# A change to a kernel

A Trainium2 kernel in raw Bass. Each change is traced through the code before it is run; then its result is given, and at the end why.

## The inputs

From the reference program:

~~~python
kernel_name = 'mk_seq_preln_d2_jaxref_r8_2b0eb3'
~~~

The reference program's inputs, by name, type and shape:

~~~text
L0_attn_x: float32 [4, 1024, 128]
L0_attn_ln1_g: float32 [128]
L0_attn_ln1_b: float32 [128]
L0_attn_Wq: float32 [128, 1024]
L0_attn_bq: float32 [1024]
L0_attn_Wk: float32 [128, 1024]
L0_attn_bk: float32 [1024]
L0_attn_Wv: float32 [128, 1024]
L0_attn_bv: float32 [1024]
L0_attn_Wg: float32 [128, 1024]
L0_attn_bg: float32 [1024]
L0_attn_decay_logit: float32 [16]
L0_attn_Wo: float32 [1024, 128]
L0_attn_bo: float32 [128]
L0_attn_ln2_g: float32 [128]
L0_attn_ln2_b: float32 [128]
L0_attn_W1: float32 [128, 512]
L0_attn_b1: float32 [512]
L0_attn_W2: float32 [512, 128]
L0_attn_b2: float32 [128]
L0_ffn_Wg: float32 [128, 16]
L0_ffn_bg: float32 [16]
L0_ffn_bias: float32 [16]
L0_ffn_W1: float32 [16, 128, 256]
L0_ffn_b1: float32 [16, 256]
L0_ffn_W2: float32 [16, 256, 128]
L0_ffn_b2: float32 [16, 128]
L1_attn_Wq: float32 [128, 128]
L1_attn_bq: float32 [128]
L1_attn_Wk: float32 [128, 128]
L1_attn_bk: float32 [128]
L1_attn_Wv: float32 [128, 128]
L1_attn_bv: float32 [128]
L1_attn_Wo: float32 [128, 128]
L1_attn_bo: float32 [128]
L1_ffn_Wq: float32 [128, 128]
L1_ffn_bq: float32 [128]
L1_ffn_Wk: float32 [128, 128]
L1_ffn_bk: float32 [128]
L1_ffn_Wv: float32 [128, 128]
L1_ffn_bv: float32 [128]
L1_ffn_Wo: float32 [128, 128]
L1_ffn_bo: float32 [128]
L1_ffn_Wg: float32 [128, 8]
L1_ffn_bg: float32 [8]
L1_ffn_W1: float32 [8, 128, 512]
L1_ffn_b1: float32 [8, 512]
L1_ffn_W2: float32 [8, 512, 128]
L1_ffn_b2: float32 [8, 128]
L1_ffn_g1: float32 [128]
L1_ffn_be1: float32 [128]
L1_ffn_g2: float32 [128]
L1_ffn_be2: float32 [128]
~~~

## The kernel

This version passes the check below. Parts that the changes do not touch are left out, as marked.

~~~python
import numpy as np
import concourse.bass as bass
from concourse import mybir
from contextlib import ExitStack, contextmanager
F32 = mybir.dt.float32
F32R = mybir.dt.float32r
U32 = mybir.dt.uint32
ALU = mybir.AluOpType
ACT = mybir.ActivationFunctionType
AX = mybir.AxisListType
B, L, D = 4, 1024, 128
P = 128
NT = L // P
HALF = 512
NH = L // HALF
TPH = HALF // P
# ... lines 17 to 19 left out
GH = 4
NG = HEADS // GH
GR = GH * DH
VW = 32
# ... lines 24 to 27 left out
                ("att0_bq", 1), ("att0_bk", 1), ("att0_bqr", 1), ("att0_bkr", 1),
                ("att1_bq", 1), ("att1_bk", 1), ("att1_bqr", 1), ("att1_bkr", 1), ("head_mask", GH)):
    COLS[name] = (at, at + n)
    at += n
NCOLS = at
ROWS = {name: i for i, name in enumerate(("bo", "b2", "att0_bv", "att0_bo", "att1_bv", "att1_bo",
# ... lines 34 to 42 stand in the diff
@contextmanager
def stage(nc, *names):
    with ExitStack() as ctx:
        sems = [ctx.enter_context(nc.semaphore(n)) for n in names]
        with nc.Block() as block:
            yield (block, *sems)
        for s in sems:
            nc.gpsimd.sem_clear(s)
        nc.all_engine_barrier()
def chain(eng, sem):
    done = [0]
    def link(ins):
        done[0] += 1
# ... lines 56 to 64 stand in the diff
            for i in range(NT):
                last = dve.bn_stats(t["stats"][:, i, :], src[:, i, :])
            link(last)
            for i in range(NT):
                last = dve.bn_aggr(t["mv"][:, i, :], t["stats"][:, i, :])
            link(last)
            dve.tensor_scalar(t["var"][:, :], t["mv"][:, :, 1], EPS, None, ALU.add).then_inc(var_ready, 1)
            dve.wait_ge(std_ready, 1)
# ... lines 73 to 77 left out
            for i in range(NT):
                last = dve.tensor_scalar(dst[:, i, :], src[:, i, :], t["mv"][:, i, 0:1], t["rstd"][:, i:i + 1],
                                         ALU.subtract, ALU.mult)
                if row_gain is None:
                    last.then_inc(tile_ready, 1)
            if row_gain is not None:
# ... lines 84 to 93 stand in the diff
            act.activation(t["std"][:, :], t["var"][:, :], ACT.Sqrt).then_inc(std_ready, 1)
            if dst_t is None:
                return
            for h in range(NH):
                act.wait_ge(turned, TPH * (h + 1))
                out, bank = dst_t[:, h * HALF:(h + 1) * HALF], t["psum"][:, h, :]
                if gain is None:
                    act.activation(out, bank, ACT.Copy)
                else:
                    act.activation(out, bank, ACT.Identity, scale=gain, bias=shift)
        @block.tensor
        def _(pe):
            if dst_t is None:
                return
            for i in range(NT):
                pe.wait_ge(tile_ready, i + 1)
                pe.transpose(t["psum"][:, i // TPH, (i % TPH) * P:(i % TPH + 1) * P], dst[:, i, :],
                             t["ident"][:, :]).then_inc(turned, 1)
def recurrence(nc, t, w):
    units = [(c, h) for c in range(CH) for h in range(NH)]
    NB, LAG, BANKS = 3, 2, 6
    psum, col, y_t = t["psum"], t["col"], t["y_t"]
    with stage(nc, "proj_done", "act_used", "dve_used", "scanned", "gated", "out_done", "x_added") as \
            (block, proj_done, act_used, dve_used, scanned, gated, out_done, x_added):
        @block.tensor
        def _(pe):
# ... lines 120 to 128 left out
            def output(u):
                c, h = units[u]
                pe.wait_ge(gated, u + 1)
                for i in range(TPH):
                    last = pe.matmul(psum[:, BANKS + h, i * P:(i + 1) * P], t["gated"][:, u % NB, i * P:(i + 1) * P],
# ... lines 134 to 143 left out
        def _(act):
            for u, (c, h) in enumerate(units):
                act.wait_ge(proj_done, 4 * u + 1)
                if u >= 2:
                    act.wait_ge(dve_used, 2 * (u - 2) + 1)
                act.activation(t["v"][:, u % 2, :], psum[:, 4 * u % BANKS, :], ACT.Identity,
                               bias=col("bv", c)).then_inc(act_used, 1)
                act.wait_ge(proj_done, 4 * u + 3)
                if u >= 2:
                    act.wait_ge(dve_used, 2 * (u - 2) + 2)
                act.activation(t["g"][:, u % 2, :], psum[:, (4 * u + 2) % BANKS, :], ACT.Sigmoid,
                               bias=col("bg", c)).then_inc(act_used, 1)
# ... lines 156 to 181 left out
        def _(pool):
            pool.tensor_tensor(t["x2"][:, :, :], t["xn"][:, :, :], t["row"]("bo"), ALU.add).then_inc(x_added, 1)
            for u in range(len(units)):
                pool.wait_ge(scanned, u + 1)
                pool.wait_ge(dve_used, 2 * u + 2)
                if u >= NB:
                    pool.wait_ge(out_done, u - NB + 1)
                pool.tensor_tensor(t["gated"][:, u % NB, :], t["state"][:, u % 2, :], t["qg"][:, u % 2, :],
                                   ALU.mult).then_inc(gated, 1)
def feed_forward(nc, t, w):
    psum, col = t["psum"], t["col"]
    with stage(nc, "hidden", "gelued", "out_done", "x_step") as (block, hidden, gelued, out_done, x_step):
        @block.tensor
        def _(pe):
# ... lines 196 to 202 left out
            for i in range(NT):
                for f in range(FF):
                    last = pe.matmul(psum[:, 6 + i // TPH, (i % TPH) * P:(i % TPH + 1) * P],
# ... lines 206 to 209 left out
        def _(act):
            for n in range(FF * NH):
                f, h = n // NH, n % NH
                act.wait_ge(hidden, n + 1)
                act.activation(t["ffh"][:, f, h * HALF:(h + 1) * HALF], psum[:, n % 6, :], ACT.Gelu,
                               bias=col("b1", f)).then_inc(gelued, 1)
        @block.gpsimd
        def _(pool):
            link = chain(pool, x_step)
            link(pool.tensor_tensor(t["x"](), t["x"](), t["x2"][:, :, :], ALU.add))
            link(pool.tensor_tensor(t["x"](), t["x"](), t["row"]("b2"), ALU.add))
        @block.vector
        def _(dve):
            dve.wait_ge(x_step, 2)
            for h in range(NH):
                dve.wait_ge(out_done, TPH * (h + 1))
                s = slice(h * TPH, (h + 1) * TPH)
                dve.tensor_tensor(t["x"](h * TPH, TPH), psum[:, 6 + h, :].rearrange("p (a d) -> p a d", d=D),
                                  t["x"](h * TPH, TPH), ALU.add)
def pick_two(dve, link, t, layer, E, to_exp, exped):
    lg, mx, ix, sel, wt, tmp = (t[k] for k in ("lg", "mx8", "ix8", "sel", "wt", "tmp2"))
# ... lines 231 to 238 left out
    for i in range(B * NT):
        last = dve.max(mx[:, i, :], lg[:, i, :])
    link(last)
    for i in range(B * NT):
        last = dve.max_index(ix[:, i, :], mx[:, i, :], lg[:, i, :])
# ... lines 244 to 255 left out
def route(nc, t, layer, E, tiles):
    psum, T, TE = t["psum"], B * NT, B * NT * E
    lg, sel, oh0, oh1, both, pos, cnt, upto = (t[k] for k in ("lg", "sel", "oh0", "oh1", "both", "pos", "cnt", "upto"))
    per, end, base = t["per"], t["end"], t["base"]
    L3 = [P, T, E]
    iota = t["iota"]
    with stage(nc, "step", "to_exp", "exped", "both_ready", "counted") as \
            (block, step, to_exp, exped, both_ready, counted):
        @block.scalar
        def _(act):
            act.wait_ge(to_exp, 1)
            if layer:
                act.activation(lg[:, :, :], lg[:, :, :], ACT.Exp).then_inc(exped, 1)
            else:
                act.activation(t["tmp2"][:, :, 1], t["tmp2"][:, :, 0], ACT.Exp).then_inc(exped, 1)
        @block.tensor
        def _(pe):
            pe.wait_ge(both_ready, 1)
            both_flat = both[:, :, :].rearrange("p t e -> p (t e)")
            pe.matmul(psum[:, 0, 0:TE], t["before"][:, :], both_flat, start=True, stop=True)
            pe.matmul(psum[:, 1, 0:TE], t["ones"][:, :], both_flat, start=True, stop=True).then_inc(counted, 1)
        @block.vector
        def _(dve):
# ... lines 279 to 284 left out
            dve.sem_inc(both_ready, 1)
            dve.wait_ge(counted, 1)
            link(dve.tensor_copy(cnt[:, :, :], psum[:, 1, 0:TE].rearrange("p (t e) -> p e t", e=E)))
            link(dve.tensor_tensor_scan(upto[:, :, :].rearrange("p e t -> p (e t)"), t["keep"][:, 0:TE],
                                        cnt[:, :, :].rearrange("p e t -> p (e t)"), 0.0, ALU.mult, ALU.add))
# ... lines 290 to 293 left out
            link(dve.tensor_tensor_scan(end[:, 0:E], t["ones"][:, 0:E], per[:, 0:E], 0.0, ALU.mult, ALU.add))
            link(dve.tensor_tensor(base[:, 0:E], end[:, 0:E], per[:, 0:E], ALU.subtract))
            link(dve.tensor_scalar(base[:, 0:E], base[:, 0:E], float(P), None, ALU.mult))
            link(dve.tensor_tensor(pos[:, :, :], psum[:, 0, 0:TE].rearrange("p (t e) -> p t e", e=E),
                                   cnt[:, :, :].rearrange("p e t -> p t e"), ALU.add))
            link(dve.tensor_tensor(pos[:, :, :], pos[:, :, :], base[:, 0:E].unsqueeze(1).to_broadcast(L3), ALU.add))
            dve.tensor_tensor(oh0[:, :, :], oh0[:, :, :], pos[:, :, :], ALU.mult)
# ... lines 301 to 361 stand in the diff
            def up(i):
                pe.wait_ge(x_ready, i + 1)
                pe.wait_ge(staged, i + 1)
                if i >= 2:
                    pe.wait_ge(activated, F * (i - 1))
                for f in range(F):
                    last = pe.matmul(psum[:, 2 + i % 2, f * P:(f + 1) * P],
                                     t["stage"][:, i % NST, W1 + f * P:W1 + (f + 1) * P], t["x_t"][:, i % 2, :],
                                     start=True, stop=True)
                last.then_inc(hidden, 1)
            def down(i):
                pe.wait_ge(activated, F * (i + 1))
                if i >= 2:
                    pe.wait_ge(y_ready, i - 1)
                for f in range(F):
                    last = pe.matmul(psum[:, 4 + i % 2, 0:P], t["hid"][:, i % 2, f, :],
                                     t["stage"][:, i % NST, W2 + f * P:W2 + (f + 1) * P],
                                     start=(f == 0), stop=(f == F - 1))
                last.then_inc(y_done, 1)
# ... lines 381 to 388 left out
        def _(act):
            for i in range(KT):
                act.wait_ge(hidden, i + 1)
                if i >= 2:
                    act.wait_ge(y_done, i - 1)
                for f in range(F):
                    act.activation(t["hid"][:, i % 2, f, :], psum[:, 2 + i % 2, f * P:(f + 1) * P], func,
                                   bias=t["stage"][:, i % NST, B1 + f:B1 + f + 1]).then_inc(activated, 1)
        @block.vector
        def _(dve):
            def x_copy(i):
                dve.wait_ge(turned, i + 1)
                if i >= 2:
                    dve.wait_ge(hidden, i - 1)
                dve.tensor_copy(t["x_t"][:, i % 2, :], psum[:, i % 2, 0:P]).then_inc(x_ready, 1)
# ... lines 404 to 435 stand in the diff
            for i in range(NT):
# ... lines 437 to 445 stand in the diff
                last = pe.matmul(t["psum"][:, 0, i * E:(i + 1) * E], t["y_t"][:, i * P:(i + 1) * P],
                                 w.gate[layer][:, 0:E], start=True, stop=True)
            last.then_inc(done, 1)
        @block.vector
        def _(dve):
            v = t["lg"][:, bass.ds(b * NT, NT), :]
            dve.wait_ge(done, 1)
            dve.tensor_tensor(v, t["psum"][:, 0, 0:NT * E].rearrange("p (t e) -> p t e", e=E),
                              t["grow"](f"moe{layer}_bg", E), ALU.add).then_inc(step, 1)
# ... lines 455 to 476 stand in the diff
                sp.wait_ge(low, NH * (k + 1))
                sp.dma_start(t["parts"][bass.ds(b, 1), 2 * k + 1, :, :], a[lo][:, :].bitcast(F32)).then_inc(stored, 16)
            sp.wait_ge(stored, 64)
        @block.tensor
        def _(pe):
            for n, (k, h) in enumerate(jobs):
                if n >= 2:
                    pe.wait_ge(rot_used, n - 1)
                for i, m in enumerate(((wq, wqr), (wk, wkr))[k]):
                    pe.matmul(psum[:, 2 * (n % 2) + i, :], m, t["y_t"][:, h * HALF:(h + 1) * HALF],
                              start=True, stop=True).then_inc(proj_done, 1)
            for i in range(NT):
                last = pe.matmul(psum[:, 4 + i // TPH, (i % TPH) * P:(i % TPH + 1) * P], t["y_t"][:, i * P:(i + 1) * P],
                                 wv, start=True, stop=True)
                if i % TPH == TPH - 1:
                    last.then_inc(v_done, 1)
        @block.vector
        def _(dve):
            def take_low(n):
                k, h = jobs[n]
                s = slice(h * HALF, (h + 1) * HALF)
                hi, lo = ((a["qh"], a["ql"]), (a["kh"], a["kl"]))[k]
# ... lines 499 to 501 left out
            for n, (k, h) in enumerate(jobs):
                s = slice(h * HALF, (h + 1) * HALF)
                name = "qk"[k]
                dve.wait_ge(proj_done, 2 * n + 1)
                if n >= 2:
                    dve.wait_ge(summed, n - 1)
                    dve.wait_ge(low, n - 1)
                dve.scalar_tensor_tensor(a["ra"][:, n % 2, :], psum[:, 2 * (n % 2), :], col(f"att{layer}_b{name}"),
                                         t["cos"][:, s], ALU.add, ALU.mult).then_inc(rot_a, 1)
                dve.wait_ge(proj_done, 2 * n + 2)
                dve.scalar_tensor_tensor(a["rb"][:, n % 2, :], psum[:, 2 * (n % 2) + 1, :],
                                         col(f"att{layer}_b{name}r"), t["sin"][:, s],
                                         ALU.add, ALU.mult).then_inc(rot_used, 1)
                dve.wait_ge(rot_a, n + 1)
                dve.wait_ge(rot_used, n + 1)
                dve.tensor_tensor(a["rot"][:, n % 2, :], a["ra"][:, n % 2, :], a["rb"][:, n % 2, :],
                                  ALU.add).then_inc(summed, 1)
                if n:
                    take_low(n - 1)
            take_low(len(jobs) - 1)
            for h in range(NH):
                dve.wait_ge(v_done, h + 1)
                bias = t["rows"][:, ROWS[f"att{layer}_bv"]:ROWS[f"att{layer}_bv"] + 1, :].to_broadcast([P, TPH, D])
                dve.tensor_tensor(t["v_all"][:, bass.ds(b * NT + h * TPH, TPH), :],
# ... lines 526 to 532 stand in the diff
        def _(act):
            for n, (k, h) in enumerate(jobs):
                s = slice(h * HALF, (h + 1) * HALF)
                act.wait_ge(summed, n + 1)
                act.activation((a["qh"], a["kh"])[k][:, s], a["rot"][:, n % 2, :], ACT.Copy).then_inc(high, 1)
# ... lines 538 to 541 left out
M_BANK, NM = 3, 3
O_BANK = 6
def load_group(sp, t, a, b, g, place, sem):
    r = slice(g * GR, (g + 1) * GR)
    for i, (q, k) in enumerate(((0, 2), (0, 3), (1, 2))):
        rows = slice(i * GR, (i + 1) * GR)
        sp.dma_start(a["qs"][rows, g, :].bitcast(F32), t["parts"][bass.ds(b, 1), q, r, :]).then_inc(sem, 16)
        sp.dma_start(a["kf"][rows, place, :].bitcast(F32), t["parts"][bass.ds(b, 1), k, r, :]).then_inc(sem, 16)
def mask_group(pool, t, a, g, place, masked):
    for j in range(GH):
        pool.tensor_scalar(a["kp"][:, g, j, :], a["kf"][:, place, :].bitcast(F32),
                           t["col"]("head_mask", j), 1.0, ALU.mult, ALU.mult).then_inc(masked, 1)
# ... lines 554 to 557 left out
def attention_start(nc, t, a):
    psum = t["psum"]
    with stage(nc, "loaded0", "loaded1", "loaded2", "cleared", "masked", "filled", "used") as \
            (block, loaded0, loaded1, loaded2, cleared, masked, filled, used):
        loaded = (loaded0, loaded1, loaded2)
        @block.sync
        def _(sp):
            for g in range(3):
                if g >= NKF:
                    sp.wait_ge(masked, GH * (g - NKF + 1))
                load_group(sp, t, a, 0, g, g % NKF, loaded[g])
        @block.gpsimd
        def _(pool):
            link = chain(pool, cleared)
            link(pool.memset(a["v"][:, :, :, DH:DH + 1], 1.0))
            link(pool.memset(a["v"][:, :, :, DH + 1:VW], 0.0))
            for n in range(NKF):
                link(pool.memset(a["kf"][3 * GR:P, n, :].bitcast(F32), 1.0))
            for g in range(NG):
                link(pool.memset(a["qs"][3 * GR:P, g, :].bitcast(F32), 0.0))
            for g in range(3):
                pool.wait_ge(loaded[g], 96)
                mask_group(pool, t, a, g, g % NKF, masked)
        @block.tensor
        def _(pe):
            pe.wait_ge(loaded[0], 96)
            pe.wait_ge(cleared, 2 + NKF + NG)
            for n in range(UN * NH):
                u, h = divmod(n, NH)
                if u % NT == 0 and h == 0:
                    pe.wait_ge(masked, u // NT + 1)
                if n >= NM:
                    pe.wait_ge(used, n - NM + 1)
                score_for_maximum(pe, a, psum[:, M_BANK + n % NM, :], 0, u, h).then_inc(filled, 1)
        @block.vector
        def _(dve):
            for n in range(UN * NH):
                dve.wait_ge(filled, n + 1)
                dve.tensor_reduce(a["mh"][:, n // NH, n % NH:n % NH + 1], psum[:, M_BANK + n % NM, :],
                                  AX.X, ALU.max).then_inc(used, 1)
            dve.wait_ge(used, UN * NH)
            dve.tensor_reduce(a["mx"][:, 0, :], a["mh"][:, :, :], AX.X, ALU.max)
def attention(nc, t, w, layer, a, b):
    psum = t["psum"]
# ... lines 602 to 614 left out
    with stage(nc, "loaded0", "loaded1", "loaded2", "loaded3", "cleared", "masked", "v_set", "filled", "used",
# ... lines 616 to 619 left out
        loaded = (loaded0, loaded1, loaded2, loaded3)
        ahead = [(b, NG - 1)] + [((b + 1) % B, g) for g in range(NG - 1)]
        @block.sync
        def _(sp):
            for m, (seq, g) in enumerate(ahead):
                if m:
                    sp.wait_ge(scored, NH * UN * m)
                if m >= NKF:
                    sp.wait_ge(masked, GH * (m - NKF + 1))
                load_group(sp, t, a, seq, g, m % NKF, loaded[m])
# ... lines 630 to 644 left out
        def _(pe):
            made = [0]
            def fill(kind, g, u, h):
# ... lines 648 to 664 left out
                else:
                    pe.wait_ge(out_copied, g + 1)
                    for i in range(TPH):
                        q = (h * TPH + i) * P
                        last = pe.transpose(bank[:, i * P:(i + 1) * P], a["o_raw"][:, q:q + P], t["ident"][:, :])
# ... lines 670 to 679 left out
            def weigh(k):
# ... lines 681 to 684 left out
                for j in range(GH):
                    slot = (GH * i + j) % NP
                    last = pe.matmul(psum[GR * j:GR * j + VW, O_BANK + h, :], a["v"][:, i, GH * g + j, :],
# ... lines 688 to 710 left out
            for i in range(NT):
                pe.wait_ge(o_copied, i // TPH + 1)
                last = pe.matmul(psum[:, M_BANK + i // TPH, (i % TPH) * P:(i % TPH + 1) * P], t["y_t"][:, i * P:(i + 1) * P],
# ... lines 714 to 777 left out
def build(nc, x_in, cols_in, rows_in, gates_in, ident_in, cos_in, sin_in, diag_in, w0_in, wo_in, w1_in, w2_in,
          att_in, gate_in, consts_in, moe0_in, moe1_in, out):
    with ExitStack() as ctx:
        names = {}
        def sb(name, shape, dt=F32, where=ctx):
            names[name] = names.get(name, 0) + 1
            return where.enter_context(nc.sbuf_tensor(f"{name}_{names[name]}", shape, dt))
        t = {}
        t["psum"] = ctx.enter_context(nc.psum_tensor("psum", [P, 8, HALF], F32))
# ... lines 787 to 789 left out
        t["y_t"] = sb("y_t", [P, L])
        cols, rows, gates = sb("cols", [P, NCOLS]), sb("rows", [P, len(ROWS), D]), sb("gates", [P, len(GATES), 16])
# ... lines 792 to 794 left out
        t["moe_loaded"] = ctx.enter_context(nc.semaphore("moe_loaded"))
        t["first_loaded"] = ctx.enter_context(nc.semaphore("first_loaded"))
# ... lines 797 to 801 left out
        t["col"] = lambda name, i=0: cols[:, COLS[name][0] + i:COLS[name][0] + i + 1]
        t["row"] = lambda name: rows[:, ROWS[name]:ROWS[name] + 1, :].to_broadcast([P, NT, D])
        t["grow"] = lambda name, E: gates[:, GATES[name]:GATES[name] + 1, 0:E].to_broadcast([P, NT, E])
        w = Weights()
        att = sb("att", [P, 2, 6, P])
# ... lines 807 to 819 stand in the diff
        with stage(nc, "loaded", "decayed") as (block, loaded, decayed):
            @block.sync
            def _(sp):
                n = 0
                for to, of in ((cols[:, :], cols_in), (rows[:, :, :], rows_in), (gates[:, :, :], gates_in),
                               (t["ident"][:, :], ident_in),
                               (t["neg_diag"][3 * GR:P, :, :], diag_in), (att[:, :, :, :], att_in),
                               (gate_w[:, :, :], gate_in), (x_all[:, :, :], x_v)):
                    sp.dma_start(to, of).then_inc(loaded, 16)
                    n += 16
                sp.wait_ge(loaded, n)
            @block.scalar
            def _(act):
                act.wait_ge(loaded, 16 * 8)
                lo, hi = COLS["decay"]
                act.activation(t["decay"][:, :], cols[:, lo:hi], ACT.Sigmoid)
        out_v = out.rearrange("b (i p) d -> b p i d", p=P)
        with ExitStack() as scope:
# ... lines 838 to 841 left out
            for name, n in (("v", 2), ("g", 2), ("kv", 2), ("state", 2), ("qg", 2), ("gated", 3)):
                t[name] = sb(name, [P, n, HALF], where=scope)
            t["ffh"] = sb("ffh", [P, FF, L], where=scope)
            loads = [(w0[:, i, :], w0_in[i]) for i in range(4)]
            loads += [(wo[:, :, :], wo_in), (w.w1[:, :], w1_in), (w.w2[:, :, :], w2_in)]
# ... lines 847 to 862 stand in the diff
                normalise(nc, t, t["xn"], t["x2"], t["y_t"], t["col"]("ln1_g"), t["col"]("ln1_b"))
                recurrence(nc, t, w)
                normalise(nc, t, t["x2"], t["xn"], t["y_t"], t["col"]("ln2_g"), t["col"]("ln2_b"))
                feed_forward(nc, t, w)
        def mixture(layer, E, F, func, rounds, KT, prepare):
            W, tiles, T = 2 * F * P + F + D, rounds * KT, B * NT
            with ExitStack() as scope:
                t["E"] = E
                t["ew"] = sb("ew", [P, E, W], where=scope)
                nc.sync.dma_start(t["ew"][:, :, :], (moe0_in, moe1_in)[layer]).then_inc(t["moe_loaded"], 16)
# ... lines 873 to 878 left out
                consts = sb("consts", [P, NCONSTS], where=scope)
                for name, (lo, hi) in CONSTS.items():
                    t[name] = consts[:, lo:hi]
                t["mx8"], t["ix8"] = sb("mx8", [P, T, 8], where=scope), sb("ix8", [P, T, 8], U32, where=scope)
                t["sel"], t["tmp2"] = sb("sel", [P, T, 2], where=scope), sb("tmp2", [P, T, 2], where=scope)
# ... lines 884 to 890 stand in the diff
                    t["x"], t["n_view"] = view(x_all, b), view(n_all, b)
                    prepare(b)
                    logits(nc, t, w, layer, b, E)
# ... lines 894 to 910 stand in the diff
            with ExitStack() as scope:
                a = {}
                t["v_all"] = sb("v_all", [P, B * NT, D], where=scope)
                target = (x_all, n_all)[layer]
                with ExitStack() as inner:
# ... lines 916 to 920 left out
                    with stage(nc, "loaded") as (block, loaded):
                        @block.sync
                        def _(sp):
                            sp.dma_start(t["cos"][:, :], cos_in).then_inc(loaded, 16)
                            sp.dma_start(t["sin"][:, :], sin_in).then_inc(loaded, 16)
                            sp.wait_ge(loaded, 32)
                    if layer == 0:
                        fetch_first(inner)
                    with nc.Fori(0, B) as b:
# ... lines 930 to 940 stand in the diff
                a["kp"] = sb("kp", [P, NG, GH, L], F32R, where=scope)
                a["p"] = sb("p", [P, NP, L], where=scope)
                a["o_raw"] = sb("o_raw", [P, L], where=scope)
                a["o"] = t["x2"]
                a["mh"] = sb("mh", [P, UN, NH], where=scope)
# ... lines 946 to 951 left out
        mixture(1, 8, 4, ACT.Gelu, 4, 18,
                lambda b: normalise(nc, t, t["n_view"](), t["xn"], t["y_t"],
                                    row_gain=t["row"]("g1"), row_shift=t["row"]("be1")))
        with ExitStack() as scope:
            fetch_first(scope)
            with nc.Fori(0, B) as b:
# ... lines 958 to 974 stand in the diff
    def swap(a):
        s = np.reshape(a, (*a.shape[:-1], HEADS, 2, DH // 2))
        return np.reshape(s[..., ::-1, :], a.shape)
    c = np.zeros((P, NCOLS), np.float32)
    r = np.arange(P)
# ... lines 980 to 992 left out
    rows = {"bo": "L0_attn_bo", "b2": "L0_attn_b2", "att0_bv": "L1_attn_bv", "att0_bo": "L1_attn_bo",
# ... lines 994 to 1002 left out
    diag[np.arange(GR), np.arange(GR) % NT, :] = -1.0
    att = []
    for wq, wk, wv, wo in ((i["L1_attn_Wq"].T, i["L1_attn_Wk"].T, i["L1_attn_Wv"].T, i["L1_attn_Wo"].T),
                           (i["L1_ffn_Wq"], i["L1_ffn_Wk"], i["L1_ffn_Wv"], i["L1_ffn_Wo"])):
        att.append(np.stack([wq, wk, swap(wq), swap(wk), wv, wo], 1))
# ... lines 1008 to 1016 stand in the diff
        e = w1.shape[0]
        return np.concatenate([
            w1.transpose(1, 0, 2), np.reshape(np.reshape(w2, (e, -1, P, D)).transpose(2, 0, 1, 3), (P, e, -1)),
            np.reshape(b1, (e, -1, P)).transpose(2, 0, 1), np.broadcast_to(b2[None], (P, e, D))], 2)
    arrays = {
# ... lines 1022 to 1040 left out
~~~

## The check

Each version is built for the chip and then run in the instruction-level simulator with its race detector on. The run must end, and the outputs must be finite and agree with the reference within bounds. A version can fail by a data race, a semaphore race, a deadlock, NaN or inf, wrong values, a read of memory that it has not written, or a refusal by the build. The simulator fills memory that was never written with NaN and refuses most reads of bytes that still belong to an earlier tile.

## Change 1, to the kernel above

~~~diff
--- before.py
+++ after.py
@@ -34,9 +34,11 @@
                                           "g1", "be1", "g2", "be2"))}
 GATES = {name: i for i, name in enumerate(("moe0_bg", "moe0_bias", "moe1_bg", "iota"))}
 FIRST_LOADS = 7
+PLACES = 6
 SLOT_TILES = 80
 CONSTS, at = {}, 0
-for name, n in (("iota", 80), ("iota128", B * NT), ("keep", 16 * B * NT), ("before", P), ("ones", P)):
+for name, n in (("iota", P), ("iota128", B * NT), ("keep", 16 * B * NT), ("before", P), ("ones", P),
+                ("place", 2 * B * NT), ("unfilled", SLOT_TILES)):
     CONSTS[name] = (at, at + n)
     at += n
 NCONSTS = at
@@ -56,9 +58,9 @@
         ins.then_inc(sem, 1)
         eng.wait_ge(sem, done[0])
     return link
-def normalise(nc, t, src, dst, dst_t=None, gain=None, shift=None, row_gain=None, row_shift=None, fetched=()):
-    with stage(nc, "dve_step", "var_ready", "std_ready", "tile_ready", "turned", "turned_used") as \
-            (block, dve_step, var_ready, std_ready, tile_ready, turned, turned_used):
+def normalise(nc, t, src, dst, dst_t=None, gain=None, shift=None, row_gain=None, row_shift=None, ahead=None):
+    with stage(nc, "dve_step", "var_ready", "std_ready", "tile_ready", "turned", "fetched") as \
+            (block, dve_step, var_ready, std_ready, tile_ready, turned, fetched):
         @block.vector
         def _(dve):
             link = chain(dve, dve_step)
@@ -84,10 +86,10 @@
                 link(last)
                 link(dve.tensor_tensor(dst[:, :, :], dst[:, :, :], row_gain, ALU.mult))
                 dve.tensor_tensor(dst[:, :, :], dst[:, :, :], row_shift, ALU.add).then_inc(tile_ready, NT)
-        if fetched:
-            @block.gpsimd
-            def _(pool):
-                fetch(pool, t, fetched)
+        if ahead is not None:
+            @block.sync
+            def _(sp):
+                fetch(sp, t, ahead, fetched)
         @block.scalar
         def _(act):
             act.wait_ge(var_ready, 1)
@@ -301,61 +303,101 @@
             link(dve.tensor_tensor(oh1[:, :, :], oh1[:, :, :], pos[:, :, :], ALU.mult))
             dve.tensor_reduce(sel[:, :, 0], oh0[:, :, :], AX.X, ALU.add)
             link(dve.tensor_reduce(sel[:, :, 1], oh1[:, :, :], AX.X, ALU.add))
-            dve.tensor_copy(t["slots"][:, :, :], sel[:, :, :])
             row = [1, tiles, E]
             link(dve.tensor_tensor(t["ended"][:, 0:tiles, :], iota[0:1, 0:tiles].unsqueeze(2).to_broadcast(row),
                                    end[0:1, 0:E].unsqueeze(1).to_broadcast(row), ALU.is_ge))
             link(dve.tensor_reduce(t["who"][:, 0:tiles], t["ended"][:, 0:tiles, :], AX.X, ALU.add))
             dve.tensor_scalar(t["expert_of"][:, 0:tiles], t["who"][:, 0:tiles], float(E - 1), None, ALU.min)
-def send(nc, t, rows):
-    with stage(nc, "unused") as (block, _s):
+def floor(dve, link, x, lowest):
+    link(dve.tensor_scalar(x, x, -lowest, None, ALU.add))
+    link(dve.tensor_scalar(x, x, float(2 ** 23), None, ALU.add))
+    link(dve.tensor_scalar(x, x, -float(2 ** 23), None, ALU.add))
+def invert(nc, t, tiles):
+    psum, T = t["psum"], B * NT
+    sel, hi, lo, NI, G = t["sel"], t["hi"], t["lo"], 4, 8
+    pairs = 2 * T
+    flat = lambda a: a[:, :, :].rearrange("p t k -> p (t k)")
+    with stage(nc, "step", "split", "lo_ready", "hi_ready", "used", "inverted") as \
+            (block, step, split, lo_ready, hi_ready, used, inverted):
+        @block.vector
+        def _(dve):
+            link = chain(dve, step)
+            link(dve.tensor_scalar(hi[:, :, :], sel[:, :, :], 1.0 / P, None, ALU.mult))
+            floor(dve, link, hi[:, :, :], 0.5 - 0.5 / P)
+            dve.sem_inc(split, 1)
+            link(dve.scalar_tensor_tensor(lo[:, :, :], hi[:, :, :], -float(P), sel[:, :, :], ALU.mult, ALU.add))
+            for c in range(pairs // G):
+                if c >= 2:
+                    dve.wait_ge(used, G * (c - 1))
+                dve.tensor_tensor(t["lo_hot"][:, c % 2, :, :], t["iota"][:, 0:P].unsqueeze(1).to_broadcast([P, G, P]),
+                                  flat(lo)[:, c * G:(c + 1) * G].unsqueeze(2).to_broadcast([P, G, P]),
+                                  ALU.is_equal).then_inc(lo_ready, 1)
+            dve.wait_ge(inverted, 1)
+            v, place, token = psum[:, 2, 0:tiles], t["place_f"][:, 0:tiles], t["token_f"][:, 0:tiles]
+            link(dve.tensor_scalar(token, v, -1.0, 0.0, ALU.add, ALU.max))
+            link(dve.tensor_scalar(token, token, 0.5, None, ALU.mult))
+            floor(dve, link, token, 0.25)
+            link(dve.tensor_scalar(place, v, 0.0, None, ALU.is_equal))
+            link(dve.tensor_tensor(place, place, t["unfilled"][:, 0:tiles], ALU.mult))
+            link(dve.tensor_tensor(place, place, v, ALU.add))
+            link(dve.tensor_scalar(place, place, -1.0, None, ALU.add))
+            dve.tensor_copy(t["token_of"][:, 0:tiles], token)
+            dve.tensor_copy(t["place_of"][:, 0:tiles], place)
         @block.gpsimd
         def _(pool):
-            pool.wait_ge(t["zeroed"], 16)
-            for i in range(B * NT):
-                for k in range(2):
-                    pool.indirect_dma_start(t["sent"], bass.IndirectOffsetOnAxis(ap=t["slots"][:, i, k:k + 1], axis=0),
-                                            rows[:, i, :], None).then_inc(t["rows_moved"], 16)
-                    t["moved"] += 16
-            pool.wait_ge(t["rows_moved"], t["moved"])
+            pool.wait_ge(split, 1)
+            for n in range(pairs):
+                if n >= NI:
+                    pool.wait_ge(used, n - NI + 1)
+                pool.tensor_scalar(t["hi_hot"][:, n % NI, 0:tiles], t["iota"][:, 0:tiles], flat(hi)[:, n:n + 1],
+                                   t["place"][:, n:n + 1], ALU.is_equal, ALU.mult).then_inc(hi_ready, 1)
+        @block.tensor
+        def _(pe):
+            for n in range(pairs):
+                if n % G == 0:
+                    pe.wait_ge(lo_ready, n // G + 1)
+                pe.wait_ge(hi_ready, n + 1)
+                last = pe.matmul(psum[:, 2, 0:tiles], t["lo_hot"][:, (n // G) % 2, n % G, :],
+                                 t["hi_hot"][:, n % NI, 0:tiles], start=(n == 0), stop=(n == pairs - 1))
+                last.then_inc(used, 1)
+            pe.wait_ge(used, pairs)
+            pe.sem_inc(inverted, 1)
 def expert_tiles(nc, t, it, KT, F, func):
     psum, W1, W2, B1 = t["psum"], 0, F * P, 2 * F * P
     B2 = B1 + F
-    NX, NST = 3, 3
-    with stage(nc, "loaded0", "loaded1", "loaded2", "staged", "turned", "x_ready", "hidden", "activated", "y_done",
-               "y_ready", "stored0", "stored1", "stored2") as \
-            (block, loaded0, loaded1, loaded2, staged, turned, x_ready, hidden, activated, y_done, y_ready,
-             stored0, stored1, stored2):
-        loaded, stored = (loaded0, loaded1, loaded2), (stored0, stored1, stored2)
-        def slots(dram, i):
-            return dram[bass.ds((it * KT + i) * P, P), :]
-        @block.sync
-        def _(sp):
-            def load(i):
+    NX, NST = PLACES, 3
+    with stage(nc, "indices", "staged", "turned", "x_ready", "hidden", "activated", "y_done", "y_ready") as \
+            (block, indices, staged, turned, x_ready, hidden, activated, y_done, y_ready):
+        def moved(sems, counts, i):
+            n = i % NX
+            turns = len(range(n, KT, NX))
+            return sems[n], it * (16 * turns) + (counts[n] + 16 * (i // NX + 1))
+        @block.gpsimd
+        def _(pool):
+            pool.tensor_copy(t["token_now"][:, 0:KT], t["token_of"][:, bass.ds(it * KT, KT)]).then_inc(indices, 1)
+            pool.tensor_copy(t["place_now"][:, 0:KT], t["place_of"][:, bass.ds(it * KT, KT)]).then_inc(indices, 1)
+            pool.wait_ge(indices, 2)
+            def gather(i):
                 if i >= NX:
-                    sp.wait_ge(turned, i - NX + 1)
-                sp.dma_start(t["x_in"][:, i % NX, :], slots(t["sent"], i)).then_inc(loaded[i % NX], 16)
+                    pool.wait_ge(turned, i - NX + 1)
+                pool.indirect_dma_start(t["x_in"][:, i % NX, :], None, t["n_rows"],
+                                        bass.IndirectOffsetOnAxis(ap=t["token_now"][:, i:i + 1], axis=0))\
+                    .then_inc(t["gathered"][i % NX], 16)
             for i in range(NX - 1):
-                load(i)
+                gather(i)
             for i in range(KT):
                 if i + NX - 1 < KT:
-                    load(i + NX - 1)
-                sp.wait_ge(y_ready, i + 1)
-                sp.dma_start(slots(t["answers"], i), t["y_out"][:, i % NX, :]).then_inc(stored[i % NX], 16)
-            for n in range(NX):
-                sp.wait_ge(stored[n], 16 * len(range(n, KT, NX)))
-        @block.gpsimd
-        def _(pool):
-            for i in range(KT):
-                e = pool.value_load(t["expert_of"][0:1, bass.ds(it * KT + i, 1)], min_val=0, max_val=t["E"] - 1)
-                if i >= NST:
-                    pool.wait_ge(y_ready, i - NST + 1)
-                pool.tensor_copy(t["stage"][:, i % NST, :], t["ew"][:, bass.ds(e, 1), :]
-                                 .rearrange("p a c -> p (a c)")).then_inc(staged, 1)
+                    gather(i + NX - 1)
+                pool.wait_ge(y_ready, i + 1)
+                pool.indirect_dma_start(t["answers"],
+                                        bass.IndirectOffsetOnAxis(ap=t["place_now"][:, i:i + 1], axis=0),
+                                        t["y_out"][:, i % NX, :], None).then_inc(t["scattered"][i % NX], 16)
+            for i in range(KT - NX, KT):
+                pool.wait_ge(*moved(t["scattered"], t["scatters"], i))
         @block.tensor
         def _(pe):
             def turn(i):
-                pe.wait_ge(loaded[i % NX], 16 * (i // NX + 1))
+                pe.wait_ge(*moved(t["gathered"], t["gathers"], i))
                 if i >= 2:
                     pe.wait_ge(x_ready, i - 1)
                 pe.transpose(psum[:, i % 2, 0:P], t["x_in"][:, i % NX, :], t["ident"][:, :]).then_inc(turned, 1)
@@ -404,32 +446,33 @@
             def y_copy(i):
                 dve.wait_ge(y_done, i + 1)
                 if i >= NX:
-                    dve.wait_ge(stored[i % NX], 16 * (i // NX))
+                    dve.wait_ge(*moved(t["scattered"], t["scatters"], i - NX))
                 dve.tensor_tensor(t["y_out"][:, i % NX, :], psum[:, 4 + i % 2, 0:P],
                                   t["stage"][:, i % NST, B2:B2 + P], ALU.add).then_inc(y_ready, 1)
+            def stage_weights(i):
+                e = dve.value_load(t["expert_of"][0:1, bass.ds(it * KT + i, 1)], min_val=0, max_val=t["E"] - 1)
+                if i >= NST:
+                    dve.wait_ge(y_ready, i - NST + 1)
+                dve.tensor_copy(t["stage"][:, i % NST, :], t["ew"][:, bass.ds(e, 1), :]
+                                .rearrange("p a c -> p (a c)")).then_inc(staged, 1)
+            stage_weights(0)
             for i in range(KT + 2):
                 if i < KT:
                     x_copy(i)
                 if i >= 2:
                     y_copy(i - 2)
-def fetch(pool, t, tiles):
-    for i in tiles:
-        for k in range(2):
-            pool.indirect_dma_start(t["back"][:, i, k, :], None, t["answers"],
-                                    bass.IndirectOffsetOnAxis(ap=t["now"][:, i, k:k + 1], axis=0))\
-                .then_inc(t["rows_back"], 16)
-def set_now(nc, t, b):
-    with stage(nc, "unused") as (block, _s):
-        @block.vector
-        def _(dve):
-            dve.tensor_copy(t["now"][:, :, :], t["slots"][:, bass.ds(b * NT, NT), :])
+                if i + 1 < KT:
+                    stage_weights(i + 1)
+def fetch(sp, t, b, sem):
+    sp.dma_start(t["back"][:, :, :, :], t["answers"][bass.ds(b * (2 * L), 2 * L), :]
+                 .rearrange("(i p k) d -> p i k d", p=P, k=2)).then_inc(sem, 16)
+    sp.wait_ge(sem, 16)
 def combine(nc, t, b, out, base):
     with stage(nc, "copied", "step") as (block, copied, step):
         @block.vector
         def _(dve):
             dve.tensor_copy(t["w_now"][:, :, :], t["wt"][:, bass.ds(b * NT, NT), :]).then_inc(copied, 1)
             dve.wait_ge(copied, 1)
-            dve.wait_ge(t["rows_back"], b * (32 * NT) + (t["fetched"] + 32 * NT))
             for i in range(NT):
                 dve.scalar_tensor_tensor(t["mixed"][:, i, :], t["back"][:, i, 0, :], t["w_now"][:, i, 0:1],
                                          base(i, 1).rearrange("p a d -> p (a d)"), ALU.mult, ALU.add).then_inc(step, 1)
@@ -437,9 +480,13 @@
                 dve.wait_ge(step, i + 1)
                 dve.scalar_tensor_tensor(out(i, 1).rearrange("p a d -> p (a d)"), t["back"][:, i, 1, :],
                                          t["w_now"][:, i, 1:2], t["mixed"][:, i, :], ALU.mult, ALU.add)
-            dve.tensor_copy(t["now"][:, :, :], t["slots"][:, bass.ds(((b + 1) % B) * NT, NT), :])
 def logits(nc, t, w, layer, b, E):
-    with stage(nc, "done", "step") as (block, done, step):
+    with stage(nc, "done", "step", "stored") as (block, done, step, stored):
+        @block.sync
+        def _(sp):
+            sp.dma_start(t["n_rows"][bass.ds(b * L, L), :].rearrange("(i p) d -> p i d", p=P),
+                         t["xn"][:, :, :]).then_inc(stored, 16)
+            sp.wait_ge(stored, 16)
         @block.tensor
         def _(pe):
             for i in range(NT):
@@ -455,22 +502,25 @@
             if layer == 0:
                 dve.wait_ge(step, 1)
                 dve.tensor_tensor(v, v, t["grow"]("moe0_bias", E), ALU.add)
-        @block.gpsimd
-        def _(pool):
-            pool.tensor_copy(t["n_view"](), t["xn"][:, :, :])
+        if layer == 1:
+            @block.gpsimd
+            def _(pool):
+                pool.tensor_copy(t["n_view"](), t["xn"][:, :, :])
 def add_to_x(nc, t, what):
     with stage(nc, "unused") as (block, _s):
         @block.vector
         def _(dve):
             dve.tensor_tensor(t["x"](), t["x"](), what[:, :, :], ALU.add)
-def attention_inputs(nc, t, w, layer, a, b, fetched=()):
+def attention_inputs(nc, t, w, layer, a, b):
     psum, col = t["psum"], t["col"]
     wq, wk, wqr, wkr, wv, wo = w.att[layer]
     jobs = [(k, h) for k in range(2) for h in range(NH)]
-    with stage(nc, "proj_done", "rot_used", "summed", "high", "low", "v_done", "stored", "rot_a") as \
-            (block, proj_done, rot_used, summed, high, low, v_done, stored, rot_a):
+    with stage(nc, "proj_done", "rot_used", "summed", "high", "low", "v_done", "stored", "rot_a", "fetched") as \
+            (block, proj_done, rot_used, summed, high, low, v_done, stored, rot_a, fetched):
         @block.sync
         def _(sp):
+            if layer == 0:
+                fetch(sp, t, (b + 1) % B, fetched)
             for k, (hi, lo) in enumerate((("qh", "ql"), ("kh", "kl"))):
                 sp.wait_ge(high, NH * (k + 1))
                 sp.dma_start(t["parts"][bass.ds(b, 1), 2 * k, :, :], a[hi][:, :].bitcast(F32)).then_inc(stored, 16)
@@ -526,7 +576,6 @@
                                   psum[:, 4 + h, :].rearrange("p (i d) -> p i d", d=D), bias, ALU.add)
         @block.gpsimd
         def _(pool):
-            fetch(pool, t, fetched)
             pool.tensor_tensor(t["sum"](), (t["x"]() if layer == 0 else t["xn"][:, :, :]),
                                t["row"](f"att{layer}_bo"), ALU.add)
         @block.scalar
@@ -807,13 +856,12 @@
         w.att = [[att[:, i, k, :] for k in range(6)] for i in range(2)]
         gate_w = sb("gate_w", [P, 2, 16])
         w.gate = [gate_w[:, i, :] for i in range(2)]
-        t["slots"], t["wt"] = sb("slots", [P, B * NT, 2], U32), sb("wt", [P, B * NT, 2])
-        t["now"], t["w_now"] = sb("now", [P, NT, 2], U32), sb("w_now", [P, NT, 2])
-        t["sent"] = nc.dram_tensor("sent", [SLOT_TILES * P, D], F32).ap()
-        t["answers"] = nc.dram_tensor("answers", [SLOT_TILES * P, D], F32).ap()
-        t["zeroed"], t["rows_moved"], t["rows_back"] = (ctx.enter_context(nc.semaphore(n))
-                                                        for n in ("zeroed", "rows_moved", "rows_back"))
-        t["moved"], t["fetched"] = 0, 0
+        t["wt"], t["w_now"] = sb("wt", [P, B * NT, 2]), sb("w_now", [P, NT, 2])
+        t["n_rows"] = nc.dram_tensor("n_rows", [B * L, D], F32).ap()
+        t["answers"] = nc.dram_tensor("answers", [2 * B * L + SLOT_TILES * P, D], F32).ap()
+        t["gathered"], t["scattered"] = ([ctx.enter_context(nc.semaphore(f"{n}{i}")) for i in range(PLACES)]
+                                         for n in ("gathered", "scattered"))
+        t["gathers"], t["scatters"] = [0] * PLACES, [0] * PLACES
         def view(tiles, b):
             return lambda i=0, n=NT: tiles[:, bass.ds(b * NT + i, n), :]
         x_v = x_in.rearrange("b (i p) d -> p (b i) d", p=P)
@@ -847,16 +895,6 @@
             assert len(loads) == FIRST_LOADS
             for to, of in loads:
                 nc.sync.dma_start(to, of).then_inc(t["first_loaded"], 16)
-            zero = sb("zero", [P, 1, D], where=scope)
-            with stage(nc, "cleared") as (block, cleared):
-                @block.vector
-                def _(dve):
-                    dve.memset(zero[:, :, :], 0.0).then_inc(cleared, 1)
-                @block.sync
-                def _(sp):
-                    sp.wait_ge(cleared, 1)
-                    sp.dma_start(t["sent"].rearrange("(i p) d -> p i d", p=P),
-                                 zero[:, :, :].to_broadcast([P, SLOT_TILES, D])).then_inc(t["zeroed"], 16)
             with nc.Fori(0, B) as b:
                 t["x"] = view(x_all, b)
                 normalise(nc, t, t["x"](), t["xn"])
@@ -884,7 +922,16 @@
                 t["ended"], t["who"] = sb("ended", [1, tiles, E], where=scope), sb("who", [1, tiles], where=scope)
                 t["expert_of"] = sb("expert_of", [1, tiles], U32, where=scope)
                 t["stage"] = sb("stage", [P, 3, W], where=scope)
-                t["x_in"], t["y_out"] = sb("x_in", [P, 3, D], where=scope), sb("y_out", [P, 3, D], where=scope)
+                t["hi"], t["lo"] = sb("hi", [P, T, 2], where=scope), sb("lo", [P, T, 2], where=scope)
+                t["lo_hot"], t["hi_hot"] = sb("lo_hot", [P, 2, 8, P], where=scope), sb("hi_hot", [P, 4, tiles], where=scope)
+                for name in ("place_f", "token_f"):
+                    t[name] = sb(name, [P, tiles], where=scope)
+                for name in ("place_of", "token_of"):
+                    t[name] = sb(name, [P, tiles], U32, where=scope)
+                for name in ("place_now", "token_now"):
+                    t[name] = sb(name, [P, KT], U32, where=scope)
+                for name in ("x_in", "y_out"):
+                    t[name] = sb(name, [P, PLACES, D], where=scope)
                 t["x_t"], t["hid"] = sb("x_t", [P, 2, P], where=scope), sb("hid", [P, 2, F, P], where=scope)
                 nc.sync.dma_start(consts[:, :], consts_in).then_inc(t["moe_loaded"], 16)
                 with nc.Fori(0, B) as b:
@@ -894,17 +941,19 @@
                 for eng in (nc.vector, nc.tensor, nc.gpsimd):
                     eng.wait_ge(t["moe_loaded"], 32 * (layer + 1))
                 route(nc, t, layer, E, tiles)
-                send(nc, t, n_all)
+                invert(nc, t, tiles)
                 with nc.Fori(0, rounds) as it:
                     expert_tiles(nc, t, it, KT, F, func)
+                for n in range(PLACES):
+                    for counts in (t["gathers"], t["scatters"]):
+                        counts[n] += 16 * rounds * len(range(n, KT, PLACES))
         def fetch_first(scope):
             t["back"] = sb("back", [P, NT, 2, D], where=scope)
             t["mixed"] = sb("mixed", [P, NT, D], where=scope)
-            set_now(nc, t, 0)
-            with stage(nc, "unused") as (block, _s):
-                @block.gpsimd
-                def _(pool):
-                    fetch(pool, t, range(NT))
+            with stage(nc, "fetched") as (block, fetched):
+                @block.sync
+                def _(sp):
+                    fetch(sp, t, 0, fetched)
         n_all = sb("n_all", [P, B * NT, D])
         mixture(0, 16, 2, ACT.Relu, 5, 16, lambda b: normalise(nc, t, t["x"](), t["xn"], t["y_t"]))
         for layer in range(2):
@@ -930,11 +979,8 @@
                         t["x"], t["sum"] = view(x_all, b), view(target, b)
                         if layer == 0:
                             combine(nc, t, b, t["x"], t["x"])
-                        near, far = (range(0, 4), range(4, NT)) if layer == 0 else ((), ())
-                        normalise(nc, t, t["x"](), t["xn"], t["y_t"], fetched=near)
-                        attention_inputs(nc, t, w, layer, a, b, fetched=far)
-                    if layer == 0:
-                        t["fetched"] += (B + 1) * 32 * NT
+                        normalise(nc, t, t["x"](), t["xn"], t["y_t"])
+                        attention_inputs(nc, t, w, layer, a, b)
                 a["v"] = sb("v_ext", [P, NT, HEADS, VW], where=scope)
                 a["qs"] = sb("qs", [P, NG, L], F32R, where=scope)
                 a["kf"] = sb("kf", [P, NKF, L], F32R, where=scope)
@@ -958,17 +1004,13 @@
                 t["x"] = view(x_all, b)
                 combine(nc, t, b, lambda i, n: t["xn"][:, i:i + n, :], view(n_all, b))
                 normalise(nc, t, t["xn"], t["x2"], row_gain=t["row"]("g2"), row_shift=t["row"]("be2"),
-                          fetched=range(NT))
+                          ahead=(b + 1) % B)
                 add_to_x(nc, t, t["x2"])
                 with stage(nc, "stored") as (block, stored):
                     @block.sync
                     def _(sp):
                         sp.dma_start(out_v[bass.ds(b, 1), :, :, :], t["x"]()).then_inc(stored, 16)
                         sp.wait_ge(stored, 16)
-            with stage(nc, "unused") as (block, _s):
-                @block.vector
-                def _(dve):
-                    dve.wait_ge(t["rows_back"], t["fetched"] + (B + 1) * 32 * NT)
 def layout(i):
     def cols(a):
         return np.reshape(a, (-1, P)).T
@@ -1008,9 +1050,12 @@
     gate_w = np.zeros((P, 2, 16), np.float32)
     gate_w[:, 0, :], gate_w[:, 1, 0:8] = i["L0_ffn_Wg"], i["L1_ffn_Wg"]
     consts = np.zeros((P, NCONSTS), np.float32)
-    for name, value in (("iota", np.arange(80)), ("iota128", P * np.arange(B * NT)),
+    for name, value in (("iota", np.arange(P)), ("iota128", P * np.arange(B * NT)),
                         ("keep", np.arange(16 * B * NT) % (B * NT) != 0), ("before", r[:, None] < r[None, :]),
-                        ("ones", np.ones(P))):
+                        ("ones", np.ones(P)),
+                        ("place", 1 + (2 * P * np.arange(B * NT)[:, None] + 2 * r[:, None, None]
+                                       + np.arange(2)).reshape(P, -1)),
+                        ("unfilled", 1 + 2 * B * L + P * np.arange(SLOT_TILES) + r[:, None])):
         consts[:, CONSTS[name][0]:CONSTS[name][1]] = value
     def expert_weights(name):
         w1, w2, b1, b2 = (i[name + n] for n in ("W1", "W2", "b1", "b2"))
~~~

### Trace

1. Hunks in order.
   - Constants: `PLACES = 6`; `iota` 80→128 wide; new `place` (64) and `unfilled` (80).
   - `normalise`: gpsimd fetch replaced by a sync `fetch(sp, t, ahead, fetched)`; `turned_used` becomes `fetched`.
   - `route`: the `slots` copy goes. `send` becomes `floor` and `invert` (PSUM bank 2, `hi`, `lo`, `lo_hot`, `hi_hot`, `token_of`, `place_of`).
   - `expert_tiles`: pool gathers from `n_rows` and scatters to `answers`; persistent semaphores `gathered[6]`, `scattered[6]`; weight staging moves to DVE.
   - `fetch` is a plain DMA; `set_now` goes; `combine` drops its `rows_back` wait and `now` copy.
   - `logits` stores `xn` to `n_rows`; the `n_view` copy stays for layer 1. `attention_inputs` fetches on SP.
   - `build`: buffers, counters, no zeroing; the end wait goes. `layout`: host constants.

2. Constants. T = 32, so `place` has 2·32 = 64 columns: 1 + 256·tile + 2·r + k. The array is `(32,1)` + `(128,1,1)` + `(2,)`, broadcasting to (128,32,2), reshaped to (P,64). Column n = 2·tile + k matches `flat`. The value is 1 + 2·token + k, at most 8192, exact in fp32. `unfilled` has shape (128,80): 1 + 8192 + 128·tile + r. `iota` in `route` is used as `iota[0:1, 0:tiles]`, still valid; `iota[...,0:E]` uses, if any, also fit.

3. Does `floor` give the floor? For sel = 128·h + l, sel/128 = h + l/128. Subtracting 0.5 − 1/256 gives h + l/128 − 0.49609. With l = 0 this lies 0.496 below h; with l = 127, 0.99219 − 0.49609 = 0.49609 above. Adding 2^23 rounds to h. For h = 0, l = 0 the sum is 2^23 − 0.496, and spacing below 2^23 is 0.5. The exact value 8388607.50390625 lies between .5 and 8388608.0, and the nearest is 8388607.5 (0.0039 away, against 0.496). Then −2^23 gives −0.5, not 0.

4. Following that: slot 0 gives hi = −0.5. More generally, h = 0 with a negative x = l/128 − 0.49609 lands below 2^23, where spacing is 0.5. Results: x in (−0.25, 0) → 0; x in (−0.75, −0.25) → −0.5. So l from 0 to 31 (x = −0.49609 … −0.2539) yields −0.5; l = 32 gives −0.246 → 0. For h ≥ 1, h − 0.496 ≥ 0.504, above 2^23 with spacing 1, and it rounds to h. So only slots 0 to 31 fail, provided each instruction rounds its output to fp32. The Trainium skill gives VectorE as FP32 internal, and each of the three is a separate instruction writing an fp32 tile.

5. Are slots 0..31 used? `base` for expert 0 is `(end - per)*P` = 0, and `pos` starts from a count of earlier tokens under `before` (r < c). So expert 0's first token has slot 0 if counting starts at 0, as `sel` directly indexed the 80·128 rows of `sent` before; unaltered lines fill `sel`. With 8192 assignments over 16 experts, expert 0 has far more than 32 entries.

6. Effect: hi = −0.5 for those pairs. `hi_hot` compares `iota[:, 0:tiles]` with −0.5: no equality, an all-zero row. `lo` = −128·(−0.5) + sel = 64 + sel; harmless on its own since hi_hot is zero. So psum[0..31, 0] stays 0: slots 0..31 read as unfilled. Up to 32 token answers are never scattered to their places; these slots scatter to trash rows 8192 + r.

7. What do the missed rows of `answers` hold? `answers` is a fresh DRAM tensor with no clearing. In layer 0, rows 2·token + k of these pairs are never written. `fetch` reads rows b·2048 to +2048 entire, the missed rows included, and `combine` multiplies them by a weight. Memory never written is NaN here, so `back` receives NaN or the read itself is refused. Does another line write them? The only writer is the scatter, indexed by `place_now`; each filled slot has a distinct place. Nothing else does.

8. Check the token floor. v − 1 = 2·token + k; ×0.5 = token + 0 or 0.5; minus 0.25 gives token ± 0.25. For token 0, k = 0: −0.25 + 2^23 = 8388607.75, a tie between 8388607.5 and 8388608.0. Round to even: 8388608 has an even mantissa (2^23 exactly) while 8388607.5 is mantissa 16777215, odd; the result is 2^23 → 0. Correct. The unfilled clamp max(−1, 0) = 0 takes the same path. This part closes, so the fault is in `hi` only, where 0.496 exceeds 0.25.

9. Could the first subtraction make it different? `-lowest` = −0.49609375, exact; 0 − 0.49609375 is exact. The second add as in step 3. No rounding rescue.

10. Matmul and handshakes. `lo_hot` chunk c reuse waits `used ≥ 8(c−1)`: c = 2 → 8, chunk 0 consumed; c = 7 → 48. `hi_hot` n = 4 waits 1. PE waits `lo_ready` n//8+1, `hi_ready` n+1. Pool waits `split` set after the chained floor. At the end `used` reaches 64, then `inverted`. Output [128, 80] fp32 is 320 bytes in bank 2. Integers to 8192 in fp32 operands raise no range question.

11. `expert_tiles`. Layer 0: KT = 16, turns are 3,3,3,3,2,2. Gather i = 6 waits `turned` 1; `moved(…, 6)` is it·48 + 32. y_copy(6) waits scatter 0, it·48 + 16. Final waits cover i = 10..15, all six places. Layer 1: KT = 18, three turns each, counts added as 16·rounds·turns. `gathered` totals are observed by PE before the transpose, and `turned` orders slot reuse. DVE: `stage_weights(i+1)` follows y_copy(i−2), and needs `y_ready` ≥ i − 1, which that copy supplies. PE `up(i)` needs `staged`; at i = 0 staged first. No cycle shows.

12. `fetch` reads `answers` after stages that waited all scatters; `(i p k)` with k = 2 matches 2·token + k. Its `back` write occurs after `combine` in an earlier stage with a barrier. `n_rows` is stored with a wait before leaving `logits`. For layer 1, missed rows would hold layer 0's values, but layer 0 fails earlier.

13. Weighing. No race or refusal appears. The certain fault is `floor` on negative sums below 2^23: slots 0..31 drop out, their `answers` rows are never written, and the first layer-0 fetch and combine take them. The class is between G, a read of unwritten DRAM, and E, the NaN it carries. The expected first report is NaN: a DRAM copy moves the fill into `back`, and `combine` on DVE meets it, whether flagged as unwritten memory or non-finite. Since the root is memory never written, the simulator's NaN fill is the messenger; the forecast settles on non-finite values met on the way, with the unwritten read as the close alternative.

Verdict before the run: it produces NaN or inf (chance of passing: 6 in 100).

### Result

The version produced NaN or inf.

~~~text
NonfiniteError: answers has 4096 nan elements, 1.5625%
~~~

## Trying a fix

Steps 3 to 7 found this: `floor` loses slots 0 to 31. The 4096 nan elements in `answers` are 32 rows of 128; 1.5625% makes the total 2048 rows, one `fetch`. The bias needs unit spacing on both sides, which 3 * 2 ** 22 gives both calls.

~~~diff
--- before.py
+++ after.py
@@ -311,6 +311,6 @@
 def floor(dve, link, x, lowest):
     link(dve.tensor_scalar(x, x, -lowest, None, ALU.add))
-    link(dve.tensor_scalar(x, x, float(2 ** 23), None, ALU.add))
-    link(dve.tensor_scalar(x, x, -float(2 ** 23), None, ALU.add))
+    link(dve.tensor_scalar(x, x, float(3 * 2 ** 22), None, ALU.add))
+    link(dve.tensor_scalar(x, x, -float(3 * 2 ** 22), None, ALU.add))
 def invert(nc, t, tiles):
     psum, T = t["psum"], B * NT
~~~

Both calls of `floor` now stay between 2^23 and 2^24, where fp32 spacing is 1: -0.496 rounds to 0, and the largest token, 4095, still fits. Slots 0 to 31 get `hi` 0, so every place is scattered before the first `fetch`. No buffer, count or semaphore changes. The remaining risk is layer 1 and the final stages, which the first run never reached; their counts and rows recount cleanly. Chance of passing: 88 in 100.

The patched version passed the check.

The run confirms the rounding fault and its cure, and that layer 1 and the final stages hold no fault that the check reports; the patched version was not run on a chip. The patch cures the fault and gives up nothing: both calls of `floor` share the two lines, so no other printed place needs mending. The token call was already right, so this run shows only that it stays right.

## Why change 1 failed

The rule is fp32 spacing, 0.5 just below 2^23 and 1 from there to 2^24, applied to the code's constants; the Trainium skill's page on VectorE says that its compute is FP32 inside. Before the change, `sel` went to `slots` with no floor, and `expert_tiles` stored every slot tile to `answers` in order. A chip would be harmed as well: stale DRAM rows would enter `combine` in place of expert answers.

The trace in hindsight. Steps 3 and 4 decided it, and steps 6 and 7 carried it to the unwritten rows. One detail is false, in step 13: "`combine` on DVE meets it". The message names `answers`, the source that `fetch` reads, and its percentage fits one fetch window, so the NaN was likely met at the fetch. The result bears out step 5's assumption, resting partly on left-out lines, that counting starts at slot 0 and that expert 0 fills these slots; step 6's "up to 32" is exactly 32 rows. The tie closed in step 8 for token 0 is correct, and the patched version passed with no second fault behind the first.

To carry over. When a change rounds by adding and subtracting a large fp32 constant, work the smallest input by hand: if the shifted value can be negative, 2^23 drops into the range with spacing 0.5. Then follow a missed match to any buffer whose clearing or full coverage depended on it.
